# Scheduling mode of the Tile context for the fused attention and expert layer

A Trainium2 kernel in Tile, reviewed for correctness before it was run.

## The reference

~~~python
import numpy as np
import jax
import jax.numpy as jnp
def _softmax(x, axis=-1):
    return jax.nn.softmax(x, axis=axis)
def _gelu(x):
    return jax.nn.gelu(x, approximate=True)
def _silu(x):
    return jax.nn.silu(x)
def _sigmoid(x):
    return jax.nn.sigmoid(x)
def _layernorm(x, axis=-1, eps=1e-05):
    m = jnp.mean(x, axis=axis, keepdims=True)
    v = jnp.var(x, axis=axis, keepdims=True)
    return (x - m) / jnp.sqrt(v + eps)
def _scatter_add(tgt, idx, src, axis=0):
    return tgt.at[idx].add(src)
def _segment_sum(src, seg, n):
    return jax.ops.segment_sum(src, seg, n)
kernel_name = 'mk_recurrent_d1_jaxref_r8_9edaf7'
def setup_inputs(seed: int=0):
    np.random.seed(seed)
    _w = jnp.asarray
    def _L0_attn_setup():
        import jax, jax.numpy as jnp
        import numpy as np
        import math
        B, S, D = (1, 256, 512)
        H, KV, HD = (32, 8, 128)
        GROUPS = H // KV
        SYS_LEN, IMG_LEN = (35, 72)
        ENH, SUP = (1.5, 0.5)
        ROPE_BASE = 10000.0
        def _rope_cos_sin(seq_len, dtype):
            inv_freq = 1.0 / ROPE_BASE ** (jnp.arange(0, HD, 2, dtype=jnp.float32) / HD)
            pos = jnp.arange(seq_len, dtype=jnp.float32)
            freqs = pos[:, None] * inv_freq[None, :]
            emb = jnp.concatenate([freqs, freqs], axis=-1)
            return (jnp.cos(emb).astype(dtype), jnp.sin(emb).astype(dtype))
        def _rotate_half(x):
            x1, x2 = (x[..., :HD // 2], x[..., HD // 2:])
            return jnp.concatenate([-x2, x1], axis=-1)
        key = jax.random.key(seed)
        ks = jax.random.split(key, 5)
        scale = 0.02
        return {'hidden_states': jax.random.normal(ks[0], (B, S, D), dtype=jnp.float32), 'wq': jax.random.normal(ks[1], (H * HD, D), dtype=jnp.float32) * scale, 'wk': jax.random.normal(ks[2], (KV * HD, D), dtype=jnp.float32) * scale, 'wv': jax.random.normal(ks[3], (KV * HD, D), dtype=jnp.float32) * scale, 'wo': jax.random.normal(ks[4], (D, H * HD), dtype=jnp.float32) * scale}
    _L0_attn_in = _L0_attn_setup()
    def _L0_ffn_setup():
        import jax, jax.numpy as jnp
        import numpy as np
        LORA_SCALE = 16.0 / jnp.sqrt(16.0)
        TOP_K = 2
        key = jax.random.key(seed)
        k1, k2, k3, k4 = jax.random.split(key, 4)
        B_, S, D, O, E, R = (4, 256, 512, 512, 4, 16)
        x = jax.random.normal(k1, (B_, S, D), dtype=jnp.float32)
        router_w = jax.random.normal(k2, (E, D), dtype=jnp.float32) * 0.02
        A = jax.random.normal(k3, (E, R, D), dtype=jnp.float32) * 0.02
        B = jax.random.normal(k4, (O,), dtype=jnp.float32)
        B = jax.random.normal(k4, (E, O, R), dtype=jnp.float32) * 0.02
        return {'x': x, 'router_w': router_w, 'A': A, 'B': B}
    _L0_ffn_in = _L0_ffn_setup()
    _d = {'L0_attn_hidden_states': _L0_attn_in['hidden_states'], 'L0_attn_wq': _L0_attn_in['wq'], 'L0_attn_wk': _L0_attn_in['wk'], 'L0_attn_wv': _L0_attn_in['wv'], 'L0_attn_wo': _L0_attn_in['wo'], 'L0_ffn_router_w': _L0_ffn_in['router_w'], 'L0_ffn_A': _L0_ffn_in['A'], 'L0_ffn_B': _L0_ffn_in['B']}
    _x0 = _d['L0_attn_hidden_states']
    _d['L0_attn_hidden_states'] = jax.random.normal(jax.random.fold_in(jax.random.key(seed), 1), (8, 256, 512), dtype=_x0.dtype)
    del _x0
    return _d
def reference(L0_attn_hidden_states, L0_attn_wq, L0_attn_wk, L0_attn_wv, L0_attn_wo, L0_ffn_router_w, L0_ffn_A, L0_ffn_B):
    def _L0_attn_ref(hidden_states, wq, wk, wv, wo):
        import jax, jax.numpy as jnp
        import numpy as np
        import math
        B, S, D = (1, 256, 512)
        H, KV, HD = (32, 8, 128)
        GROUPS = H // KV
        SYS_LEN, IMG_LEN = (35, 72)
        ENH, SUP = (1.5, 0.5)
        ROPE_BASE = 10000.0
        def _rope_cos_sin(seq_len, dtype):
            inv_freq = 1.0 / ROPE_BASE ** (jnp.arange(0, HD, 2, dtype=jnp.float32) / HD)
            pos = jnp.arange(seq_len, dtype=jnp.float32)
            freqs = pos[:, None] * inv_freq[None, :]
            emb = jnp.concatenate([freqs, freqs], axis=-1)
            return (jnp.cos(emb).astype(dtype), jnp.sin(emb).astype(dtype))
        def _rotate_half(x):
            x1, x2 = (x[..., :HD // 2], x[..., HD // 2:])
            return jnp.concatenate([-x2, x1], axis=-1)
        bsz, q_len, _ = hidden_states.shape
        dt = hidden_states.dtype
        q = (hidden_states @ wq.T).reshape(bsz, q_len, H, HD).transpose(0, 2, 1, 3)
        k = (hidden_states @ wk.T).reshape(bsz, q_len, KV, HD).transpose(0, 2, 1, 3)
        v = (hidden_states @ wv.T).reshape(bsz, q_len, KV, HD).transpose(0, 2, 1, 3)
        cos, sin = _rope_cos_sin(q_len, dt)
        q = q * cos + _rotate_half(q) * sin
        k = k * cos + _rotate_half(k) * sin
        k = jnp.repeat(k, GROUPS, axis=1)
        v = jnp.repeat(v, GROUPS, axis=1)
        scores = jnp.einsum('bhqd,bhkd->bhqk', q, k) / math.sqrt(HD)
        kpos = jnp.arange(q_len)
        key_scale = jnp.where(kpos < SYS_LEN, SUP, jnp.where(kpos < SYS_LEN + IMG_LEN, ENH, 1.0)).astype(dt)
        qpos = jnp.arange(q_len)
        row_sel = (qpos >= SYS_LEN + IMG_LEN)[:, None]
        scale = jnp.where(row_sel, key_scale[None, :], jnp.ones((), dt))
        scores = scores * scale
        causal = jnp.where(qpos[:, None] >= kpos[None, :], 0.0, jnp.finfo(jnp.float32).min)
        scores = scores + causal.astype(dt)
        probs = jax.nn.softmax(scores.astype(jnp.float32), axis=-1).astype(dt)
        attn = jnp.einsum('bhqk,bhkd->bhqd', probs, v)
        attn = attn.transpose(0, 2, 1, 3).reshape(bsz, q_len, H * HD)
        return attn @ wo.T
    def _L0_ffn_ref(x, router_w, A, B):
        import jax, jax.numpy as jnp
        import numpy as np
        LORA_SCALE = 16.0 / jnp.sqrt(16.0)
        TOP_K = 2
        D = x.shape[-1]
        flat = x.reshape(-1, D)
        logits = flat @ router_w.T
        topk_vals, topk_idx = jax.lax.top_k(logits, TOP_K)
        sparse = jnp.full_like(logits, -jnp.inf)
        rows = jnp.arange(logits.shape[0])[:, None]
        sparse = sparse.at[rows, topk_idx].set(topk_vals)
        gates = jax.nn.softmax(sparse, axis=-1)
        mid = jnp.einsum('tf,erf->ter', flat, A)
        all_deltas = jnp.einsum('ter,eor->teo', mid, B) * LORA_SCALE
        delta = jnp.einsum('te,teo->to', gates, all_deltas)
        return delta.reshape(*x.shape[:-1], -1)
    x = L0_attn_hidden_states
    xn = _layernorm(x, axis=-1)
    s = _L0_attn_ref(xn, L0_attn_wq, L0_attn_wk, L0_attn_wv, L0_attn_wo)
    g = _silu(_L0_ffn_ref(xn, L0_ffn_router_w, L0_ffn_A, L0_ffn_B))
    x = x + s * g
    return x
_drawn_inputs = setup_inputs
def setup_inputs(seed=0):
    import zlib
    import numpy as np
    out = dict(_drawn_inputs(seed))
    spreads = {}
    factors = {'L0_attn_wq': 8.0,
     'L0_attn_wk': 8.0,
     'L0_attn_wv': 8.0,
     'L0_attn_wo': 8.0,
     'L0_ffn_router_w': 8.0,
     'L0_ffn_A': 8.0,
     'L0_ffn_B': 8.0}
    for name, (base, spread) in spreads.items():
        noise = np.random.default_rng([zlib.crc32(name.encode()), seed]).standard_normal(out[name].shape)
        drawn = base * np.exp(spread * noise) if base else spread * noise
        out[name] = jnp.asarray(drawn.astype(out[name].dtype))
    for name, factor in factors.items():
        out[name] = (out[name] * factor).astype(out[name].dtype)
    return out
~~~

## The kernel before

This version passed the check below.

~~~python
from contextlib import ExitStack
import numpy as np
import concourse.bass as bass
import concourse.tile as tile
from concourse import mybir
from concourse._compat import with_exitstack
from concourse.masks import make_identity
F32 = mybir.dt.float32
AF = mybir.ActivationFunctionType
ALU = mybir.AluOpType
AX = mybir.AxisListType
PSUM = bass.MemoryType.PSUM
DRAM = bass.MemoryType.DRAM
P = 128
B, S, D = 8, 256, 512
H, KV, HD = 32, 8, 128
G = H // KV
SYS, IMG = 35, 72
ENH, SUP = 1.5, 0.5
E, R, O = 4, 16, 512
LORA_SCALE = 4.0
EPS = 1e-5
NB = 2
TB = NB * S
NTB = B // NB
NT = TB // P
DC = D // P
BLK = 32
NI = S // BLK
NQ = P // BLK
ISQ = 1.0 / float(np.sqrt(HD))
BIG = float(np.finfo(np.float32).max)
EXP_MAX = 87.0
MIX = (SYS + IMG) // BLK
C_COS, C_SIN, C_KS, C_MASK, C_MIX, C_TRI, C_END = np.cumsum([0, S, S, P, S, P, E * E]).tolist()
A11, A12, A22, S3, S1, S2, S4 = range(7)
A21 = S3
KQ, VQ, NQUAD = KV, KV + 2, KV + 4
def constants():
    f = np.float32
    inv = f(1.0) / f(10000.0) ** (np.arange(0, HD, 2, dtype=f) / f(HD))
    ang = np.arange(S, dtype=f)[:, None] * inv[None, :]
    ang = np.concatenate([ang, ang], axis=1).T
    sign = np.where(np.arange(HD) < HD // 2, -1.0, 1.0).astype(f)[:, None]
    pos = np.arange(S)
    ks = np.where(pos < SYS, SUP, np.where(pos < SYS + IMG, ENH, 1.0)).astype(f)
    q, k = (np.arange(P) % BLK)[:, None], np.arange(BLK)[None, :]
    c = np.zeros((P, C_END), f)
    c[:, C_COS:C_SIN] = np.cos(ang)
    c[:, C_SIN:C_KS] = np.sin(ang) * sign
    c[:, C_KS:C_MASK] = ks[:P]
    c[:, C_MIX - BLK : C_MIX] = np.where(q >= k, f(0), f(-BIG))
    c[:, C_MIX:C_TRI] = np.where(MIX * BLK + q >= SYS + IMG, ks[None, :P], f(1))
    e, j = np.arange(E)[:, None], np.arange(E)[None, :]
    c[:, C_TRI:C_END] = (j < e).astype(f).reshape(1, E * E)
    return c
def quad_weights(wq, wk, wv):
    w = np.concatenate([wq, wk, wv]).reshape(NQUAD, 2, 2 * P, 2, 2, P)
    w = w.transpose(0, 1, 3, 5, 4, 2)
    return np.stack([w[:, 0, 0], w[:, 0, 1], w[:, 1, 1], w[:, 1, 0]], axis=2)
@with_exitstack
def layer(ctx: ExitStack, tc: tile.TileContext, x, wquad, woT, raT, bT, table, out):
    nc = tc.nc
    pool = lambda name, bufs, **kw: ctx.enter_context(tc.tile_pool(name=name, bufs=bufs, **kw))
    keep = pool("keep", 1)
    one = pool("one", 1)
    two = pool("two", 2)
    three = pool("three", 3)
    four = pool("four", 4)
    five = pool("five", 5)
    ps_mm = pool("ps_mm", 4, space=PSUM)
    ps_sc = pool("ps_sc", 2, space=PSUM)
    ps_av = pool("ps_av", 2, space=PSUM)
    bounce = pool("bounce", 4, space=DRAM)
    store = pool("store", 1, space=DRAM)
    tab = keep.tile([P, C_END], F32, tag="tab", name="tab")
    ra = keep.tile([P, DC, E + E * R], F32, tag="ra", name="ra")
    bt = keep.tile([E * R, O], F32, tag="bt", name="bt")
    ident = keep.tile([P, P], F32, tag="ident", name="ident")
    probs_sb = keep.tile([P, NI, NI, BLK], F32, tag="p", name="p")
    sums = [
        store.tile([P, 7, 2 * 2 * P], F32, tag=f"sums{i}", name=f"sums{i}") for i in range(NQUAD)
    ]
    def load_x(tb):
        tiles = []
        for t in range(NT):
            xt = three.tile([P, D], F32, tag="x", name=f"x{tb}_{t}")
            nc.sync.dma_start(out=xt, in_=x[bass.ds(tb * TB + t * P, P), :])
            tiles.append(xt)
        return tiles
    def layer_norm(tb):
        XB = one.tile([P, 2, NB, 2, S], F32, tag="XB", name=f"XB{tb}")
        XT = one.tile([P, 4, 2, S], F32, tag="XT", name=f"XT{tb}")
        mv = two.tile([P, NT, 2], F32, tag="mv", name=f"mv{tb}")
        rstd = two.tile([P, NT], F32, tag="rstd", name=f"rstd{tb}")
        xs = load_x(tb)
        for t in range(NT):
            st = two.tile([P, 6], F32, tag="st", name=f"st{tb}_{t}")
            nc.vector.bn_stats(out=st, in_=xs[t])
            nc.vector.bn_aggr(out=mv[:, t, :], in_=st)
            r = rstd[:, t : t + 1]
            nc.vector.tensor_scalar_add(r, mv[:, t, 1:2], EPS)
            nc.scalar.sqrt(r, r)
            nc.vector.reciprocal(r, r)
            xn = two.tile([P, D], F32, tag="m", name=f"xn{tb}_{t}")
            nc.vector.tensor_scalar(
                out=xn, in0=xs[t], scalar1=mv[:, t, 0:1], scalar2=r,
                op0=ALU.subtract, op1=ALU.mult,
            )
            pt = ps_mm.tile([P, 2, 2, P], F32, tag="mm", name=f"xp{tb}_{t}")
            for c in range(DC):
                nc.tensor.transpose(pt[:, c // 2, c % 2, :], xn[:, bass.ts(c, P)], ident)
            nc.scalar.copy(XB[:, :, t // 2, :, bass.ts(t % 2, P)], pt)
        b11, b12, b21, b22 = XB[:, 0, 0], XB[:, 0, 1], XB[:, 1, 0], XB[:, 1, 1]
        t1, t2, t3, t4 = (XT[:, i] for i in range(4))
        nc.vector.tensor_sub(t1, b12, b11)
        nc.vector.tensor_sub(t2, b22, t1)
        nc.vector.tensor_sub(t3, b22, b12)
        nc.vector.tensor_sub(t4, b21, t2)
        return XB, XT
    def load_weights(tb, quad):
        w = two.tile([P, 7, 2, 2 * P], F32, tag="w", name=f"w{tb}_{quad}")
        if tb:
            nc.sync.dma_start(out=w, in_=sums[quad].rearrange("p i (c m) -> p i c m", c=2))
            return w
        nc.sync.dma_start(out=w[:, :4], in_=wquad[quad])
        sub, add = nc.gpsimd.tensor_sub, nc.gpsimd.tensor_add
        add(w[:, S1], w[:, A21], w[:, A22])
        sub(w[:, S2], w[:, S1], w[:, A11])
        sub(w[:, S3], w[:, A11], w[:, A21])
        sub(w[:, S4], w[:, A12], w[:, S2])
        nc.sync.dma_start(out=sums[quad].rearrange("p i (c m) -> p i c m", c=2), in_=w)
        return w
    def project(w, X, out11, out21, out12, out22, rows, name):
        XB, XT = X
        new = lambda what: ps_mm.tile([P, 2, S], F32, tag="mm", name=f"{what}{name}")
        side = lambda what: four.tile([P, 2, S], F32, tag="side", name=f"{what}{name}")
        def product(ps, i, xb, first):
            for m in range(2):
                for c in range(2):
                    a, b = w[:, i, c, :], xb[:, c, :]
                    if rows:
                        a, b = b, a
                    nc.tensor.matmul(
                        ps[:, m, :], lhsT=a[:, bass.ts(m, P)], rhs=b,
                        start=first and m == c == 0, stop=c == 1, skip_group_check=True,
                    )
        pa, pd, pe = new("pa"), new("pd"), new("pe")
        p1, u2, u3 = side("p1"), side("u2"), side("u3")
        product(pa, A11, XB[:, 0, 0], True)
        nc.scalar.copy(p1, pa)
        product(pe, A12, XB[:, 1, 0], True)
        nc.vector.tensor_add(out11, pe, p1)
        product(pa, S2, XT[:, 1], False)
        nc.scalar.copy(u2, pa)
        product(pd, S1, XT[:, 0], True)
        product(pa, S3, XT[:, 2], False)
        nc.scalar.copy(u3, pa)
        product(pa, A22, XT[:, 3], False)
        nc.scalar.copy(out21, pa)
        nc.vector.tensor_add(out22, pd, u3)
        product(pd, S4, XB[:, 1, 1], False)
        nc.vector.tensor_add(out12, pd, u2)
    def rope(src, dst, name):
        n = dst.shape[2]
        half = HD // 2
        split = lambda ap: ap.rearrange("p h (i s) -> p h i s", i=n)
        wide = lambda c: (
            tab[:, c : c + S].rearrange("p (i s) -> p i s", i=n).unsqueeze(1)
            .to_broadcast([P, G, n, S // n])
        )
        sw = two.tile([P, G, S], F32, tag="sw", name=f"sw{name}")
        nc.sync.dma_start(out=sw[:half], in_=src[half:])
        nc.sync.dma_start(out=sw[half:], in_=src[:half])
        nc.vector.tensor_mul(dst, split(src), wide(C_COS))
        nc.gpsimd.tensor_mul(split(sw), split(sw), wide(C_SIN))
        nc.gpsimd.tensor_add(dst, dst, split(sw))
    def halves(tiles, inner):
        return [inner(tiles[b], f) for b in range(NB) for f in range(2)]
    keys, vals, queries, probs, attn, gates, finals, acc = {}, {}, {}, {}, {}, {}, {}, {}
    def keys_values(tb, half, X):
        n = f"{tb}_{half}"
        w = load_weights(tb, KQ + half)
        kc = [two.tile([P, G, S], F32, tag="c", name=f"kc{n}_{b}") for b in range(NB)]
        part = lambda t, f: t[:, 2 * f : 2 * f + 2, :]
        project(w, X, *halves(kc, part), False, f"k{n}")
        for b in range(NB):
            kk = three.tile([P, G, 3, P], F32, tag="kk", name=f"kk{n}_{b}")
            rope(kc[b], kk[:, :, ::2, :], f"k{n}_{b}")
            nc.gpsimd.tensor_mul(
                kk[:, :, 1, :], kk[:, :, 0, :],
                tab[:, C_KS:C_MASK].unsqueeze(1).to_broadcast([P, G, P]),
            )
            keys[tb, half, b] = kk
        w = load_weights(tb, VQ + half)
        v = [three.tile([P, 2, G * HD], F32, tag="v", name=f"v{n}_{b}") for b in range(NB)]
        part = lambda t, f: t[:, :, bass.ts(f, 2 * HD)]
        project(w, X, *halves(v, part), True, f"v{n}")
        for b in range(NB):
            vals[tb, half, b] = v[b]
    def query(tb, g, X):
        n = f"{tb}_{g}"
        w = load_weights(tb, g)
        qc = [two.tile([P, G, S], F32, tag="c", name=f"qc{n}_{b}") for b in range(NB)]
        part = lambda t, f: t[:, 2 * f : 2 * f + 2, :]
        project(w, X, *halves(qc, part), False, f"q{n}")
        for b in range(NB):
            qT = three.tile([P, NI, G, BLK], F32, tag="qT", name=f"qT{n}_{b}")
            rope(qc[b], qT.rearrange("p i h s -> p h i s"), f"q{n}_{b}")
            queries[tb, g, b] = qT
    def softmax(tb, g, b):
        n = f"{tb}_{g}_{b}"
        qT = queries.pop((tb, g, b))
        kk = keys[tb, g // G, b][:, g % G].rearrange("p i s -> p (i s)")
        least = two.tile([P, NI], F32, tag="least", name=f"least{n}")
        total = two.tile([P, NI], F32, tag="total", name=f"total{n}")
        p = probs_sb
        for rows in ((7, 6), (5, 4, 3), (2, 1, 0)):
            width = BLK * sum(i + 1 for i in rows)
            sc = ps_sc.tile([P, width], F32, tag="sc", name=f"sc{n}_{rows[0]}")
            z = three.tile([P, width], F32, tag="z", name=f"z{n}_{rows[0]}")
            at = 0
            for i in rows:
                size = BLK * (i + 1)
                first = P if i >= NQ else 0
                nc.tensor.matmul(
                    sc[:, at : at + size],
                    lhsT=qT[:, i].rearrange("p h s -> p (h s)"),
                    rhs=kk[:, first : first + size],
                    start=True, stop=True,
                )
                at += size
            at = 0
            for i in rows:
                size = BLK * (i + 1)
                cols = slice(at, at + size)
                at += size
                if i == MIX:
                    nc.vector.tensor_mul(sc[:, cols], sc[:, cols], tab[:, C_MIX:C_TRI])
                nc.vector.tensor_tensor_reduce(
                    out=z[:, cols],
                    in0=sc[:, cols],
                    in1=tab[:, C_MIX - size : C_MIX],
                    scale=-ISQ,
                    scalar=BIG,
                    op0=ALU.add,
                    op1=ALU.min,
                    accum_out=least[:, i : i + 1],
                )
                nc.scalar.activation(
                    p[:, : i + 1, i, :],
                    z[:, cols].rearrange("p (j c) -> p j c", c=BLK),
                    AF.Exp,
                    bias=least[:, i : i + 1],
                    scale=-1.0,
                    accum_out=total[:, i : i + 1],
                )
        nc.vector.reciprocal(total, total)
        for i in range(NI):
            nc.scalar.activation(
                p[:, : i + 1, i, :], p[:, : i + 1, i, :], AF.Copy, scale=total[:, i : i + 1]
            )
        blocks = one.tile([P, NQ, 3 * P], F32, tag="blocks", name=f"blocks{n}")
        nc.vector.transpose(
            blocks[:, :, : 2 * P], p[:, :NQ].rearrange("p j i c -> p j (i c)")
        )
        nc.vector.transpose(
            blocks[:, :, 2 * P :], p[:, NQ:, NQ:].rearrange("p j i c -> p j (i c)")
        )
        there = bounce.tile([G, BLK, NQ, 3 * P], F32, tag="there", name=f"there{n}")
        nc.sync.dma_start(out=there.rearrange("h a j c -> (h a) j c"), in_=blocks)
        pT = two.tile([P, G, 3, P], F32, tag="pT", name=f"pT{n}")
        for j in range(NQ):
            nc.sync.dma_start(
                out=pT[j * BLK : (j + 1) * BLK].rearrange("p h i c -> p h (i c)"),
                in_=there[:, :, j, :].rearrange("h a c -> a h c"),
            )
        probs[tb, g, b] = pT
    def values(tb, g, b):
        n = f"{tb}_{g}_{b}"
        pT = probs.pop((tb, g, b))
        v = vals[tb, g // G, b][:, :, bass.ts(g % G, HD)]
        for t in range(2):
            av = ps_av.tile([P, G, P], F32, tag="av", name=f"av{n}_{t}")
            for k in range(t + 1):
                nc.tensor.matmul(
                    av, lhsT=v[:, k, :], rhs=pT[:, :, t + k, :], start=k == 0, stop=k == t
                )
            aT = four.tile([P, G, P], F32, tag="aT", name=f"aT{n}_{t}")
            nc.scalar.copy(aT, av)
            attn[tb, g, 2 * b + t] = aT
    def load_out_weights(tb, g):
        wo = []
        for half in range(2):
            w = three.tile([P, 2, D], F32, tag="wo", name=f"wo{tb}_{g}_{half}")
            rows = woT[bass.ds((G * g + 2 * half) * HD, 2 * HD), :]
            nc.sync.dma_start(out=w, in_=rows.rearrange("(h p) o -> p h o", p=P))
            wo += [w[:, 0], w[:, 1]]
        return wo
    out_weights = {}
    def out_project(tb, g, b):
        if b == 0:
            out_weights[tb, g] = load_out_weights(tb, g)
        wo = out_weights[tb, g]
        for t in range(2 * b, 2 * b + 2):
            aT = attn.pop((tb, g, t))
            ps = ps_mm.tile([P, D], F32, tag="mm", name=f"po{tb}_{g}_{t}")
            for h in range(G):
                nc.tensor.matmul(ps, lhsT=aT[:, h, :], rhs=wo[h], start=h == 0, stop=h == G - 1)
            if g == 0:
                s = acc[tb, t] = five.tile([P, D], F32, tag="s", name=f"s{tb}_{t}")
                nc.vector.tensor_copy(s, ps)
                continue
            s = acc[tb, t]
            nc.vector.tensor_add(s, s, ps)
            if g == KV - 1:
                xt = three.tile([P, D], F32, tag="x", name=f"xf{tb}_{t}")
                rows = bass.ds(tb * TB + t * P, P)
                nc.sync.dma_start(out=xt, in_=x[rows, :])
                nc.gpsimd.tensor_mul(s, s, gates.pop((tb, t)))
                nc.gpsimd.tensor_add(s, s, xt)
                nc.sync.dma_start(out=out[rows, :], in_=s)
    def experts(tb, XB):
        n = f"e{tb}"
        lm = ps_mm.tile([P, NT, E + E * R], F32, tag="mm", name=f"lm{n}")
        for t in range(NT):
            for c in range(DC):
                nc.tensor.matmul(
                    lm[:, t, :],
                    lhsT=XB[:, c // 2, t // 2, c % 2, bass.ts(t % 2, P)],
                    rhs=ra[:, c, :],
                    start=(c == 0),
                    stop=(c == DC - 1),
                )
        lg = one.tile([P, NT, E], F32, tag="lg", name=f"lg{n}")
        gt = one.tile([P, NT, E, E], F32, tag="gt", name=f"gt{n}")
        eq = one.tile([P, NT, E, E], F32, tag="eq", name=f"eq{n}")
        rank = one.tile([P, NT, E], F32, tag="rank", name=f"rank{n}")
        top = one.tile([P, NT], F32, tag="top", name=f"top{n}")
        gate = one.tile([P, NT, E], F32, tag="gate", name=f"gate{n}")
        gm = one.tile([P, NT, E * R], F32, tag="gm", name=f"gm{n}")
        nc.vector.tensor_copy(lg, lm[:, :, :E])
        mine = lg.unsqueeze(3).to_broadcast([P, NT, E, E])
        other = lg.unsqueeze(2).to_broadcast([P, NT, E, E])
        tri = tab[:, C_TRI:C_END].unsqueeze(1).to_broadcast([P, NT, E * E])
        flat = lambda ap: ap.rearrange("p t e j -> p t (e j)")
        nc.vector.tensor_tensor(gt, other, mine, ALU.is_gt)
        nc.vector.tensor_tensor(eq, other, mine, ALU.is_equal)
        nc.vector.tensor_mul(flat(eq), flat(eq), tri)
        nc.vector.tensor_add(gt, gt, eq)
        nc.vector.tensor_reduce(rank, gt, AX.X, ALU.add)
        nc.vector.tensor_scalar(rank, rank, 1.5, None, op0=ALU.is_lt)
        nc.vector.tensor_reduce(top, lg, AX.X, ALU.max)
        wide = top.unsqueeze(2).to_broadcast([P, NT, E])
        nc.vector.tensor_sub(gate, lg, wide)
        nc.scalar.activation(gate, gate, AF.Exp)
        nc.vector.tensor_mul(gate, gate, rank)
        nc.vector.tensor_reduce(top, gate, AX.X, ALU.add)
        nc.vector.reciprocal(top, top)
        nc.vector.tensor_scalar_mul(top, top, LORA_SCALE)
        nc.vector.tensor_mul(gate, gate, wide)
        for t in range(NT):
            nc.vector.tensor_mul(
                gm[:, t, :].rearrange("p (e r) -> p e r", e=E),
                lm[:, t, E:].rearrange("p (e r) -> p e r", e=E),
                gate[:, t, :].unsqueeze(2).to_broadcast([P, E, R]),
            )
        gp = ps_mm.tile([E * R, TB], F32, tag="mm", name=f"gp{n}")
        for t in range(NT):
            nc.tensor.transpose(gp[:, bass.ts(t, P)], gm[:, t, :], ident)
        gmT = one.tile([E * R, TB], F32, tag="gmT", name=f"gmT{n}")
        nc.scalar.copy(gmT, gp)
        for t in range(NT):
            dl = ps_mm.tile([P, O], F32, tag="mm", name=f"dl{n}_{t}")
            nc.tensor.matmul(dl, lhsT=gmT[:, bass.ts(t, P)], rhs=bt, start=True, stop=True)
            w = four.tile([P, O], F32, tag="gates", name=f"gates{n}_{t}")
            nc.vector.tensor_scalar(w, dl, -1.0, EXP_MAX, op0=ALU.mult, op1=ALU.min)
            nc.scalar.activation(w, w, AF.Exp)
            nc.vector.tensor_scalar_add(w, w, 1.0)
            nc.vector.reciprocal(w, w)
            nc.vector.tensor_mul(w, dl, w)
            gates[tb, t] = w
    make_identity(nc, ident)
    nc.gpsimd.memset(probs_sb, 0.0)
    X = layer_norm(0)
    nc.sync.dma_start(out=tab, in_=table)
    nc.sync.dma_start(out=ra, in_=raT.rearrange("(c p) m -> p c m", p=P))
    nc.sync.dma_start(out=bt, in_=bT)
    keys_values(0, 0, X)
    query(0, 0, X)
    steps = [(tb, g) for tb in range(NTB) for g in range(KV)]
    units = [(tb, g, b) for tb, g in steps for b in range(NB)]
    for n, (tb, g) in enumerate(steps):
        if g == 1:
            experts(tb, X[0])
        if n + 1 < len(steps):
            tb1, g1 = steps[n + 1]
            if g1 == 0:
                X = layer_norm(tb1)
            if g1 % G == 0:
                keys_values(tb1, g1 // G, X)
            query(tb1, g1, X)
        for b in range(NB):
            u = NB * n + b
            softmax(*units[u])
            if u >= 1:
                values(*units[u - 1])
            if u >= 2:
                out_project(*units[u - 2])
    values(*units[-1])
    out_project(*units[-2])
    out_project(*units[-1])
def kernel(
    L0_attn_hidden_states, L0_attn_wq, L0_attn_wk, L0_attn_wv, L0_attn_wo,
    L0_ffn_router_w, L0_ffn_A, L0_ffn_B,
):
    import concourse.bacc as bacc
    from concourse.bass_utils import run_bass_kernel_spmd
    a = np.asarray
    arrays = {
        "x": a(L0_attn_hidden_states).reshape(B * S, D),
        "wquad": quad_weights(a(L0_attn_wq), a(L0_attn_wk), a(L0_attn_wv)),
        "woT": a(L0_attn_wo).T,
        "raT": np.concatenate([a(L0_ffn_router_w), a(L0_ffn_A).reshape(E * R, D)]).T,
        "bT": a(L0_ffn_B).transpose(0, 2, 1).reshape(E * R, O),
        "table": constants(),
    }
    arrays = {f"in_{k}_dram": np.ascontiguousarray(v) for k, v in arrays.items()}
    nc = bacc.Bacc("TRN2", target_bir_lowering=False, num_devices=1)
    args = [
        nc.dram_tensor(k, v.shape, mybir.dt.from_np(v.dtype), kind="ExternalInput").ap()
        for k, v in arrays.items()
    ]
    args.append(nc.dram_tensor("out_0_dram", (B * S, D), F32, kind="ExternalOutput").ap())
    with tile.TileContext(nc, schedule_with_timeline_sim=True) as tc:
        layer(tc, *args)
    r = run_bass_kernel_spmd(nc, [arrays], core_ids=[0])
    return r.results[0]["out_0_dram"].reshape(B, S, D)
~~~

## The change

The kernel body is left as it is, and only the way its instructions are ordered changes. The context stops scheduling with the timeline simulation and asks for a linear order with `linearize=True`, so that the emitted stream follows the order in which `layer` writes it. The hand-written software pipeline (query one step ahead, `values` one unit behind, `out_project` two behind) is then the order that executes.

~~~diff
--- before.py
+++ after.py
@@ -431,8 +431,8 @@
         nc.dram_tensor(k, v.shape, mybir.dt.from_np(v.dtype), kind="ExternalInput").ap()
         for k, v in arrays.items()
     ]
     args.append(nc.dram_tensor("out_0_dram", (B * S, D), F32, kind="ExternalOutput").ap())
-    with tile.TileContext(nc, schedule_with_timeline_sim=True) as tc:
+    with tile.TileContext(nc, linearize=True) as tc:
         layer(tc, *args)
     r = run_bass_kernel_spmd(nc, [arrays], core_ids=[0])
     return r.results[0]["out_0_dram"].reshape(B, S, D)
~~~

## The check

The check is the build for the chip, then a run in the instruction-level simulator with its race detector on. The run must end, and the outputs must be finite and agree with the reference within bounds. The ways it can end:

A. it passes
B. a data race: two accesses to the same memory (SBUF, PSUM or DRAM) that nothing orders, a PSUM bank conflict among them
C. a semaphore race: a wait that different increments can meet, or an increment or clear that is not ordered with a wait and can change what the wait sees
D. deadlock or hang: instructions wait on each other for ever, whether the build finds the cycle, the simulator stops, or the run times out
E. NaN or inf turns up in an output or on the way
F. wrong values: finite, but they differ from the reference by more than the check allows
G. a read of memory that was never written or still holds another tile's data, or an access out of bounds
H. the build refuses the kernel: no space, an operand or instruction that the hardware rules do not allow, or a check of the builder such as low-precision accumulation
I. the chip stops the program with an error

## The review, before the run

The arithmetic, shapes, layouts and constants are those of the version that passed. The risk lies in what a fixed order does to slots. A tile takes its slot at its first write and frees it after its last accessor. For each tag, the number of tiles live in source order must therefore never exceed `bufs`. The old scheduler could let a blocked write wait while later ready work ran; a linear order cannot.

**`x`, three slots (least trusted).** `NT = TB // P` is 512 / 128 = 4. `load_x` issues all four `nc.sync.dma_start(out=xt, ...)` before `layer_norm` touches any of them.
- `x0_0`, `x0_1` and `x0_2` fill the three slots of tag `x` in the pool `three`.
- `x0_3` needs the slot of `x0_0`. The last reader of `x0_0` is the `tensor_scalar(... in0=xs[t] ...)` that makes `xn0_0`, and it comes after the fourth load in source order.
- If that load must precede the reader, the load waits for a release that waits for the load.

**`qT`, three slots.** `query(0, 0, X)` leaves two live. At n = 0, `query(tb1, g1, X)` writes two more before `softmax(0,0,0)` reads the first. That is four live against three.

**`kk` and `v`, three slots each.** At n = 3, `keys_values(0, 1, X)` writes two new tiles of each. The two old `kk` are still needed by `softmax(0,3,b)` and the two old `v` by `values(0,3,b)`. Again it is four against three.

**A weaker meaning: program order per engine only.** The `x` case would then survive, because SP waits while VectorE proceeds. The `qT` case would not.
- VectorE blocks at `tensor_mul(dst, ...)` for `qT0_1_1`, waiting for the score matmuls of unit (0,0,0) to finish with `qT0_0_0`.
- Those matmuls use three `sc` tiles from two slots.
- The third needs the first to be drained by `tensor_tensor_reduce`, which sits behind the blocked multiply on VectorE. This is a cycle too.

**A way out.** If `linearize` only serialises an order that the scheduler has already chosen, the reordering survives and the kernel passes. Nothing in the diff shows that, and the name suggests source order.

**Tags that fit a linear order:**
- `mm`, four slots: `project` holds `pa`, `pd` and `pe`, and each is drained before the next call. The other users take turns.
- `sc` (two) and `av` (two): each tile is consumed in the same loop pass. Banks are 4 + 2 + 2 = 8.
- `w`, `c`, `sw` and `m`, two each: at most two are live.
- `side`, four: three per `project`.
- `pT`, two: unit u is written while u-1 is live, and u-1 is read next.
- `aT`, four: two from u-1 plus two from u-2.
- `wo`, three: two per group, finished after b = 1.
- `s`, five: four accumulators; the next block starts at u = 18, after units 14 and 15 are stored.
- `gates`, four: popped by u = 17; `experts(1, ...)` runs at n = 9, before u = 18.
- `XB` and `XT`, one each: the last use for block 0 is `query(0,7)` at n = 6; `layer_norm(1)` comes at n = 7.

**Races and semaphores.** All semaphores come from Tile and none are written by hand. A new race or bank collision is therefore unlikely.

**PSUM accumulation.** In `project`, only the first product on each bank clears the written bits, and the copies of partial sums out of `pa` are ordered by the tracked dependencies. The Trainium skill's PSUM page allows such a synchronised read in mid-group. Nothing changed here.

**Uninitialised reads and numerics.** `memset(probs_sb, 0.0)` still precedes every use of `p`. `tab`, `ra` and `bt` are loaded before their readers. Values do not depend on the schedule.

**Space.** Pool sizes are unchanged, so an out-of-space refusal is unlikely. An unsupported combination of context options is a small risk.

The expected failure is a slot deadlock found while the kernel is built, first at the load of `x0_3`.

A 0.11, B 0.01, C 0.01, D 0.82, E 0.005, F 0.01, G 0.01, H 0.02, I 0.005.

Forecast: D

## The result

The version deadlocked.

~~~text
DeadlockException: Deadlock detected!
Tile x0_3_118 (needed by I-119, InstDMACopy from kernel.py::88) is waiting for a slot of tag 'x' of pool 'three' (bufs=3); all of that tag's slots are held by x0_0_112, x0_1_114, x0_2_116.
If the tiles on a line above must be live at the same time, raise bufs= for their tag or give some of them another tag.
  line 435, in kernel: with tile.TileContext(nc, linearize=True) as tc:
~~~

## Why

The change is one line: `with tile.TileContext(nc, linearize=True) as tc:` replaces `with tile.TileContext(nc, schedule_with_timeline_sim=True) as tc:`. The body of `layer` is the same in both versions. The old version passed, so the fault is a mismatch between the new ordering and the slot counts in the body.

**Code order at the first call, `layer_norm(0)`.**
- `xs = load_x(tb)` runs first. Its loop makes `NT` = 512 / 128 = 4 tiles of tag `x` from the pool `three`, which has three slots for that tag.
- In order, the loop writes `x0_0`, `x0_1`, `x0_2` and `x0_3` with `nc.sync.dma_start(out=xt, ...)`.
- Only after that loop does `layer_norm` read them. The last reader of `x0_0` is the `tensor_scalar` with `in0=xs[t]` on trip t = 0.

So the holders' writes come before the waiter, and the holders' readers come after it. The DMA into `x0_3` waits for a slot. A slot is freed when `x0_0` has had its last reader. In a linear order that reader waits its turn behind the DMA into `x0_3`, which closes the cycle.

The tool names exactly this: `x0_3_118` waits on tag 'x', bufs=3, held by `x0_0_112, x0_1_114, x0_2_116`. With the old argument the scheduler could run the first tile's statistics and normalisation before the fourth load, so three slots were enough.

The message also tells something about the mode. If only each engine's own order were kept, VectorE, with ScalarE's square root in between, could have finished with `x0_0` while SP waited. The stop at `x0_3` fits an order held across engines.

**Repair.** None is shown. The smallest that a run supports is to restore `schedule_with_timeline_sim=True`. That gives back the version that passed, and it is a cure, because the scheduler may again place readers before a blocked load.

**Keeping `linearize=True` (not run).**
- For `x`, move each load into the loop of `layer_norm`, or give the tag four slots. That removes only the reported line.
- `qT` then has four tiles live: two from `query(0, 0, X)` and two from the next `query`, both before `softmax(0,0,0)`.
- `kk` and `v` reach four at n = 3, when `keys_values(0, 1, X)` runs before the last uses of the old pair.
- One more slot for all four tags costs 2 + 4 + 6 + 4 = 16 KiB per partition. The tiles declared now add up to about 201 KiB before padding. The Trainium skill's SBUF page gives about 208 KiB usable, so the sum is too large. Some of these tags would need their producers moved nearer their consumers, or space would have to be freed elsewhere.

The projection, softmax and expert arithmetic has nothing to do with the fault.

**Not settled.** The line removed one argument and added another, and no run separates the two. The message reports one waiter, so the `qT`, `kk` and `v` counts are reasoning from the code.

## On a chip

Nothing reaches the chip: the tool message is a `DeadlockException` raised at the `TileContext` line of `kernel`, before `run_bass_kernel_spmd` is called. It is a failure to produce a program at all, not a checker's objection to one that would run. This rests on the message and on the order of lines in the code.

## The review in hindsight

The review was right in both the letter and the place. The deciding step was to count live tiles per tag in source order, with the rule that the number "must therefore never exceed `bufs`". It then set `NT` = 4 against three slots and found the last reader of `x0_0` after the fourth load. The tool names that waiter and those three holders.

It also asked what would follow if `linearize` kept only each engine's order. It worked out a second cycle through `qT` and the two `sc` slots. The stop at `x0_3` fits the stricter meaning, so that second cycle was not needed, but it made the forecast depend less on what the option means.

The "way out", that the option might only serialise an already chosen order, could not be closed from the diff. It was left open with a modest chance for A, which was fair.

## What to carry to other kernels

When a change fixes or narrows the order in which a Tile kernel is scheduled, recount every tag: the tiles live at once in the order now imposed must fit in `bufs`. A kernel that passed under a reordering scheduler may have relied on readers being moved ahead of a blocked write.

Look first at helpers that load a whole list of tiles before any is read, and at hand-written prefetching. Fixing only the tag in the message may uncover the next one, so count them all, and add up the SBUF bytes before raising `bufs`.
